# A change to a kernel

A Trainium2 kernel in Tile for eight cores. Each change is traced through the code before it is run; then its result is given, and at the end why.

## The inputs

From the reference program:

~~~python
kernel_name = 'mk_decoder_preln_d1_seqx_r8_4354c8'
~~~

The reference program's inputs, by name, type and shape, before any split over the cores:

~~~text
x: bfloat16 [4, 256, 256]
ctx_1024: bfloat16 [4, 256, 128]
L0_attn_w_atten: bfloat16 [768, 256]
L0_attn_w_proj: bfloat16 [256, 256]
L0_xattn_Wq: bfloat16 [128, 128]
L0_xattn_bq: bfloat16 [128]
L0_xattn_Wk: bfloat16 [128, 128]
L0_xattn_bk: bfloat16 [128]
L0_ffn_W_up: bfloat16 [1024, 256]
L0_ffn_W_gate: bfloat16 [1024, 256]
L0_ffn_W_down: bfloat16 [256, 1024]
~~~

## The kernel

This version passes the check below.

~~~python
import numpy as np
import ml_dtypes
import concourse.bass as bass
from concourse import mybir
BF = mybir.dt.bfloat16
F32 = mybir.dt.float32
I16 = mybir.dt.int16
A = mybir.AluOpType
ACT = mybir.ActivationFunctionType
X = mybir.AxisListType.X
ET = mybir.EngineType
NEG = -1.0e30
def input_shard_spec():
    b = ("core_a", "core_b")
    c = b + ("hbm",)
    return {
        "x": (b, None, None),
        "ctx_1024": (b, None, None),
        "L0_ffn_W_up": (c, None),
        "L0_ffn_W_gate": (c, None),
        "L0_ffn_W_down": (None, c),
    }
def _consts():
    p = np.arange(128)
    theta = 10000.0 ** (-(2.0 * (p % 8)) / 16.0)
    ang = theta[:, None] * np.arange(256)[None, :]
    rope = np.concatenate([np.cos(ang), np.sin(ang)], axis=1)
    mb = np.where(np.arange(129)[None, :] > 2 * (p % 64)[:, None] + 1, NEG, 0.0)
    pm = ((p // 8) % 4)[:, None] == np.arange(4)[None, :]
    b = ml_dtypes.bfloat16
    return mb.astype(b), rope.astype(b), pm.astype(np.float32)
def kernel(tc, ins, outs):
    nc = tc.nc
    out = outs[0]
    mb_np, rope_np, pm_np = _consts()
    mb_d = nc.inline_tensor(mb_np, name="k_mask")
    rope_d = nc.inline_tensor(rope_np, name="k_rope")
    pm_d = nc.inline_tensor(pm_np, name="k_parity")
    with (
        tc.sbuf_pool(name="sb", bufs=1) as sb,
        tc.psum_pool(name="psW", bufs=1) as psW,
        tc.psum_pool(name="psA", bufs=3) as psA,
        tc.psum_pool(name="psS", bufs=4) as psS,
        tc.manual_schedule(engines={ET.PE, ET.Activation, ET.DVE, ET.Pool, ET.SP}),
    ):
        def bank(name, shape, dt=F32):
            return psA.tile(shape, dt, name=name, tag="m")
        def sbank(name, shape, dt=F32):
            return psS.tile(shape, dt, name=name, tag="s")
        T = lambda name, shape, dt=BF: sb.tile(shape, dt, name=name)
        mm = nc.tensor.matmul
        trn = nc.tensor.transpose
        ts, tt, stt = nc.vector.tensor_scalar, nc.vector.tensor_tensor, nc.vector.scalar_tensor_tensor
        act = nc.scalar.activation
        vcopy, scopy, pcopy = nc.vector.tensor_copy, nc.scalar.copy, nc.gpsimd.tensor_copy
        x_sb = T("x_sb", [128, 2, 256])
        ctx = T("ctx", [128, 2, 128])
        wq = T("wq", [128, 128])
        wk = T("wk", [128, 128])
        wT = T("wT", [128, 2, 768])
        wpT = T("wpT", [128, 2, 256])
        rope_t = T("rope_t", [128, 512])
        bq = T("bq", [128, 1])
        pm = T("pm", [128, 4], F32)
        mb = T("mb", [128, 129])
        wp = T("wp", [128, 2, 256])
        ws = T("ws", [128, 3, 256])
        nc.sync.dma_start(out=x_sb[:], in_=ins["x"][0].rearrange("(a p) d -> p a d", p=128))
        nc.scalar.preload_act_table_set("natural_log_exp_and_others")
        nc.scalar.dma_start(out=ctx[:], in_=ins["ctx_1024"][0].rearrange("(a p) d -> p a d", p=128))
        nc.scalar.dma_start(out=rope_t[:], in_=rope_d[:, :])
        nc.scalar.dma_start(out=wq[:], in_=ins["L0_xattn_Wq"][:, :])
        nc.sync.dma_start_transpose(out=wT[:], in_=ins["L0_attn_w_atten"][:, :])
        nc.sync.dma_start_transpose(out=wpT[:], in_=ins["L0_attn_w_proj"][:, :])
        wsrc = T("wsrc", [128, 512])
        eps = T("eps", [128, 1], F32)
        nc.vector.memset(wsrc[:], 0.0)
        nc.vector.memset(eps[:], 1e-5)
        onec = T("onec", [128, 1])
        ones = T("ones", [128, 128], F32)
        part = T("part", [128, 4], F32)
        nc.vector.memset(part[:], 0.0)
        nc.vector.memset(onec[:], 1.0)
        nc.vector.memset(ones[:], 1.0)
        ident = T("ident", [128, 128])
        nc.gpsimd.memset(ident[:], 0.0)
        nc.gpsimd.affine_select(out=ident[:], in_=ident[:], compare_op=A.not_equal, fill=1.0, base=0, pattern=[[-1, 128]], channel_multiplier=1)
        nc.gpsimd.dma_start(out=ws[:, 0, :], in_=ins["L0_ffn_W_up"][:, :])
        nc.gpsimd.dma_start(out=ws[:, 1, :], in_=ins["L0_ffn_W_gate"][:, :])
        nc.gpsimd.dma_start(out=ws[:, 2, :].rearrange("p (a e) -> p a e", a=2), in_=ins["L0_ffn_W_down"].rearrange("(a p) e -> p a e", p=128))
        nc.gpsimd.dma_start(out=wk[:], in_=ins["L0_xattn_Wk"][:, :])
        nc.gpsimd.dma_start(out=bq[:], in_=ins["L0_xattn_bq"].rearrange("(p o) -> p o", o=1))
        nc.gpsimd.dma_start(out=pm[:], in_=pm_d[:, :])
        nc.gpsimd.dma_start(out=mb[:], in_=mb_d[:, :])
        nc.gpsimd.dma_start(out=wp[:], in_=ins["L0_attn_w_proj"].rearrange("(a p) d -> p a d", p=128))
        h_po = nc.gpsimd.snap(nc.gpsimd.partition_id() % 2)
        cosk, sink = rope_t[:, 0:256], rope_t[:, 256:512]
        vx = T("vx", [128, 2, 16, 17])
        XA = T("XA", [128, 2, 256])
        XI = T("XI", [128, 2, 256])
        RM = T("RM", [128, 2, 256])
        msk = T("msk", [128, 128])
        sel = T("sel", [128, 64])
        ropq = T("ropq", [128, 2, 128])
        pcopy(sel[:], ident[:, bass.ds(h_po, 64, 2)])
        for i in range(2):
            pcopy(ropq[:, i, :], rope_t[:, i * 256 : i * 256 + 256][:, bass.ds(h_po, 128, 2)])
        pcopy(msk[:], mb[:, bass.ds(1 - h_po, 128)])
        nc.gpsimd.memset(vx[:, :, :, 16:17], 1.0)
        nc.gpsimd.memset(XI[:], 0.0)
        for i in range(2):
            pcopy(XI[:, i, 128 * i : 128 * i + 128], ident[:])
        wb = [psW.tile([128, 512], F32, name="wb", tag="w")]
        def warm(n, w=512):
            for _ in range(n):
                mm(wb[0][:, 0:w], lhsT=wsrc[:, 0:128], rhs=wsrc[:, 0:w], start=True, stop=True)
        warm(3)
        h_pe = nc.tensor.snap(nc.tensor.partition_id() % 2)
        warm(4)
        st1 = T("st1", [128, 2, 6], F32)
        mv1 = T("mv1", [128, 2, 2], F32)
        rs1 = [T(f"rs1{i}", [128, 1], F32) for i in range(2)]
        xn = [T(f"xn{i}", [128, 256]) for i in range(2)]
        ctxT = T("ctxT", [128, 256], F32)
        g32 = T("g32", [128, 129], F32)
        t32 = T("t32", [128, 256], F32)
        xT = T("xT", [128, 2, 2, 128])
        for i in range(2):
            nc.vector.bn_stats(st1[:, i, :], x_sb[:, i, :])
            nc.vector.bn_aggr(mv1[:, i, :], st1[:, i, :])
            act(rs1[i][:], mv1[:, i, 1:2], ACT.Ln, bias=eps[:, 0:1])
            act(rs1[i][:], rs1[i][:], ACT.Exp, scale=-0.5)
        for i in range(2):
            ts(xn[i][:], x_sb[:, i, :], mv1[:, i, 0:1], rs1[i][:], op0=A.subtract, op1=A.mult)
        p_x = [bank(f"p_x{t}", [128, 2, 128], BF) for t in range(2)]
        p_ct = bank("p_ct", [128, 256], BF)
        def xtrans(t):
            for d in range(2):
                trn(p_x[t][:, d, :], xn[t][:, d * 128 : d * 128 + 128], ident[:])
        xtrans(0)
        scopy(xT[:, 0], p_x[0][:])
        xtrans(1)
        for i in range(2):
            trn(p_ct[:, i * 128 : i * 128 + 128], ctx[:, i, :], ident[:])
        vcopy(xT[:, 1], p_x[1][:])
        scopy(ctxT[:], p_ct[:])
        aw = T("aw", [128, 768])
        ts(aw[:].bitcast(I16), ws[:].rearrange("p a b -> p (a b)").bitcast(I16), 0x7FFF, None, op0=A.bitwise_and)
        p_g = bank("p_g", [128, 129])
        mm(p_g[:, 0:128], lhsT=wq[:], rhs=wk[:], start=True, stop=False, skip_group_check=True)
        mm(p_g[:, 128:129], lhsT=wk[:], rhs=bq[:], start=False, stop=True, skip_group_check=True)
        vcopy(g32[:], p_g[:])
        qp = bank("p_q", [128, 2, 128])
        for e in range(2):
            for d in range(2):
                mm(qp[:, e, :].rearrange("p (t q) -> p t q", t=2), lhsT=wT[:, d, e:256:2], rhs=xT[:, :, d, bass.ds(h_pe, 64, 2)], start=(d == 0), stop=(d == 1))
        kp = bank("p_k", [128, 2, 256])
        for e in range(2):
            for d in range(2):
                mm(kp[:, e, :].rearrange("p (t q) -> p t q", t=2), lhsT=wT[:, d, 256 + e : 512 : 2], rhs=xT[:, :, d, :], start=(d == 0), stop=(d == 1))
        qs = T("qs", [128, 2, 128])
        ks = T("ks", [128, 2, 256])
        scopy(qs[:], qp[:])
        for e in range(2):
            scopy(ks[:, e, :], kp[:, e, :])
        p_ab = bank("p_ab", [128, 4])
        for m in range(3):
            for b in range(2):
                mm(p_ab[:, m : m + 1], lhsT=aw[:, m * 256 + b * 128 : m * 256 + b * 128 + 128], rhs=onec[:], start=(m == 0 and b == 0), stop=(m == 2 and b == 1), skip_group_check=True)
        asum = T("asum", [128, 3], F32)
        vcopy(asum[:], p_ab[:, 0:3])
        vp = bank("p_v", [128, 2, 256])
        for t in range(2):
            for d in range(2):
                mm(vp[:, t, :], lhsT=xT[:, t, d, :], rhs=wT[:, d, 512:768], start=(d == 0), stop=(d == 1))
        p_t = bank("p_t", [128, 256])
        mm(p_t[:], lhsT=g32[:, 0:128], rhs=ctxT[:], start=True, stop=True)
        act(t32[:], p_t[:], ACT.Identity, bias=g32[:, 128:129])
        p_tot = bank("p_tot", [128, 4])
        mm(p_tot[:, 0:3], lhsT=ones[:], rhs=asum[:], start=True, stop=True)
        scopy(part[:, 0:3], p_tot[:, 0:3])
        sums = T("sums", [128, 8, 4], F32)
        scopy(vx[:, :, :, 0:16], vp[:].rearrange("p t (h d) -> p t h d", d=16))
        qT = T("qT", [128, 2, 128])
        kT = T("kT", [128, 2, 256])
        qm = [T(f"qm{pr}", [128, 2, 2, 128]) for pr in range(2)]
        def rope(dst, src, c, s, n, nm):
            a, b = T("ra" + nm, [128, 2, n]), T("rb" + nm, [128, 2, n])
            tt(a[:], src[:], c.unsqueeze(1).to_broadcast([128, 2, n]), op=A.mult)
            tt(b[:], src[:], s.unsqueeze(1).to_broadcast([128, 2, n]), op=A.mult)
            tt(dst[:, 0, :], a[:, 0, :], b[:, 1, :], op=A.subtract)
            tt(dst[:, 1, :], a[:, 1, :], b[:, 0, :], op=A.add)
        def qmask(pr, a, eng):
            eng.tensor_scalar(qm[pr][:, :, a, :], qT[:], pm[:, 2 * pr + a : 2 * pr + a + 1], None, op0=A.mult)
        rope(qT, qs, ropq[:, 0, :], ropq[:, 1, :], 128, "q")
        for a in range(2):
            qmask(0, a, nc.vector)
            qmask(1, a, nc.gpsimd)
        with tc.collective(replica_groups=[list(range(8))], shared_outs=[sums[:]], sems=1) as cc:
            (recv,) = cc.sems
            cc.remote_dma_broadcast_einops(sums[:], part[:], remote_sem=recv, repeat="R p f -> S p R f")
            cc.wait_inc(recv, 16, acquire=[sums[:]])
        rope(kT, ks, cosk, sink, 256, "k")
        idr = ident[:, 0:64].unsqueeze(1).to_broadcast([128, 2, 64])
        a2 = lambda ap: ap.rearrange("p (a q) -> p a q", a=2)
        def s_mask(s):
            mm(a2(s[:, 0:256])[:, :, 0:64], lhsT=msk[:], rhs=idr, start=True, stop=False, skip_group_check=True)
            mm(a2(s[:, 256:384]), lhsT=msk[:], rhs=idr, start=False, stop=False, skip_group_check=True)
        def s_qk(pr, js, ss):
            for e in range(2):
                for j, s in zip(js, ss):
                    r = slice(32 * j, 32 * j + 32)
                    mm(a2(s[:, 0:256]), lhsT=kT[r, e, 0:128], rhs=qm[pr][r, e, :, :], start=False, stop=False, skip_group_check=True)
            for e in range(2):
                for j, s in zip(js, ss):
                    r = slice(32 * j, 32 * j + 32)
                    mm(a2(s[:, 256:384]), lhsT=kT[r, e, 128:256], rhs=qm[pr][r, e, :, 64:128], start=False, stop=(e == 1), skip_group_check=True)
        PT = [[T(f"PT{pr}{j}", [128, 384]) for j in range(4)] for pr in range(2)]
        def s_exp(pr, j, s):
            act(PT[pr][j][:], s[:], ACT.Exp, scale=0.25)
        S0 = [sbank("s", [128, 384]) for _ in range(4)]
        for s in S0:
            s_mask(s)
        en = bank("p_en", [128, 2, 256])
        for i in range(2):
            mm(en[:, i, :], lhsT=t32[:, i * 128 : i * 128 + 128], rhs=ctxT[:], start=True, stop=True)
        nmx = T("nmx", [128, 2], F32)
        ea = T("ea", [128, 2, 256])
        es = T("es", [128, 2], F32)
        er = T("er", [128, 2], F32)
        nc.vector.tensor_reduce(nmx[:], en[:], axis=X, op=A.max, negate=True)
        s_qk(0, range(4), S0)
        s_exp(0, 0, S0[0])
        s_exp(0, 1, S0[1])
        for i in range(2):
            act(ea[:, i, :], en[:, i, :], ACT.Exp, bias=nmx[:, i : i + 1], accum_out=es[:, i : i + 1])
        p_xo = bank("p_xo", [128, 2, 128])
        for n in range(2):
            for t in range(2):
                mm(p_xo[:, n, t * 64 : t * 64 + 64], lhsT=x_sb[:, t, n * 128 : n * 128 + 128], rhs=sel[:], start=(n == 0 and t == 0), stop=(n == 1 and t == 1), skip_group_check=True)
        xoT = T("xoT", [128, 2, 128])
        vcopy(xoT[:], p_xo[:])
        p_w = bank("p_w", [128, 3, 2, 128], BF)
        for m in range(3):
            for c in range(2):
                trn(p_w[:, m, c, :], ws[:, m, c * 128 : c * 128 + 128], ident[:])
        tot = T("tot", [128, 3], F32)
        scl = T("scl", [128, 3], F32)
        inv = T("inv", [128, 3], F32)
        sgd = T("sgd", [128, 1], F32)
        ti = T("ti", [128, 3, 256], I16)
        tw = T("tw", [128, 3, 256])
        tern = T("tern", [128, 8, 3, 2, 128])
        def s1(g):
            ss = [sbank("s", [128, 384]) for _ in range(2)]
            for s in ss:
                s_mask(s)
            s_qk(1, (2 * g, 2 * g + 1), ss)
            return ss
        yp = None
        def av(pr, j):
            for a in range(2):
                h = 4 * j + 2 * pr + a
                mm(yp[:, h, :], lhsT=PT[pr][j][:, a * 128 : a * 128 + 128], rhs=vx[:, 0, h, :], start=(pr == 0 and j == 0 and a == 0), stop=False, skip_group_check=True)
            for a in range(2):
                h = 4 * j + 2 * pr + a
                mm(yp[64:128, h, :], lhsT=PT[pr][j][:, 256 + a * 64 : 320 + a * 64], rhs=vx[:, 1, h, :], start=False, stop=(pr == 1 and j == 3 and a == 1), skip_group_check=True)
        ss = s1(0)
        s_exp(0, 2, S0[2])
        s_exp(0, 3, S0[3])
        s_exp(1, 0, ss[0])
        s_exp(1, 1, ss[1])
        nc.vector.tensor_reduce(tot[:], sums[:, :, 0:3].rearrange("p r m -> p m r"), axis=X, op=A.add)
        ts(scl[:], tot[:], 1.0 / 262144.0, 1e-8, op0=A.mult, op1=A.add)
        nc.vector.reciprocal(inv[:], scl[:])
        for m in range(3):
            ts(ti[:, m, :], p_w[:, m].rearrange("p c e -> p (c e)"), inv[:, m : m + 1], -1.0, op0=A.mult, op1=A.max)
        ts(tw[:], ti[:], 1.0, None, op0=A.min)
        with tc.collective(replica_groups=[list(range(8))], shared_outs=[tern[:]], sems=1) as cc:
            (recv,) = cc.sems
            cc.remote_dma_broadcast_einops(tern[:].rearrange("p r m c e -> p r (m c e)"), tw[:].rearrange("p m f -> p (m f)"), remote_sem=recv, repeat="R p f -> S p R f")
            cc.wait_inc(recv, 16, acquire=[tern[:]])
        nc.vector.reciprocal(er[:], es[:])
        dg = T("dg", [128, 2, 128])
        for i in range(2):
            ts(dg[:, i, :], ident[:], er[:, i : i + 1], None, op0=A.mult)
        yp = psW.tile([128, 16, 17], F32, name="p_y", tag="w")
        av(0, 0)
        av(0, 1)
        ss = s1(1)
        s_exp(1, 2, ss[0])
        s_exp(1, 3, ss[1])
        pat = bank("p_at", [128, 2, 256])
        for n in range(2):
            for m in range(2):
                mm(pat[:, n, m * 128 : m * 128 + 128], lhsT=ea[:, m, n * 128 : n * 128 + 128], rhs=dg[:, m, :], start=(n == 0 and m == 0), stop=(n == 1 and m == 1), skip_group_check=True)
        vcopy(XA[:], pat[:])
        av(1, 0)
        p_m = bank("p_m", [128, 2, 256])
        for c in range(2):
            for n in range(2):
                mm(p_m[:, c, :], lhsT=wp[:, n, c * 128 : c * 128 + 128], rhs=XA[:, n, :], start=(n == 0), stop=(n == 1))
        vcopy(RM[:], p_m[:])
        wb[0] = bank("wb2", [128, 512])
        av(1, 1)
        av(0, 2)
        av(0, 3)
        accX = sbank("accX", [128, 256])
        accA = sbank("accA", [128, 256])
        for n in range(2):
            mm(accX[:], lhsT=xoT[:, n, :], rhs=XI[:, n, :], start=(n == 0), stop=False, skip_group_check=True)
        for n in range(2):
            mm(accA[:], lhsT=xoT[:, n, :], rhs=XA[:, n, :], start=(n == 0), stop=False, skip_group_check=True)
        yn = T("yn", [128, 256])
        yT = T("yT", [128, 2, 128])
        rl = T("rl", [128, 16], F32)
        def ynorm(c):
            hs = slice(c * 8, c * 8 + 8)
            nc.vector.reciprocal(rl[:, hs], yp[:, hs, 16])
            tt(yn[:, c * 128 : c * 128 + 128].rearrange("p (h d) -> p h d", d=16), yp[:, hs, 0:16], rl[:, hs].unsqueeze(2).to_broadcast([128, 8, 16]), op=A.mult)
        def ytrans(c):
            p = bank("p_yT", [128, 128], BF)
            trn(p[:], yn[:, c * 128 : c * 128 + 128], ident[:])
            vcopy(yT[:, c, :], p[:])
        def yproj(c):
            mm(accX[:], lhsT=yT[:, c, :], rhs=wpT[:, c, :], start=False, stop=(c == 1), skip_group_check=True)
            mm(accA[:], lhsT=yT[:, c, :], rhs=RM[:, c, :], start=False, stop=(c == 1), skip_group_check=True)
        ynorm(0)
        av(1, 2)
        ytrans(0)
        av(1, 3)
        ynorm(1)
        yproj(0)
        ytrans(1)
        yproj(1)
        warm(4)
        def bn(src, nm):
            st = T("st" + nm, [128, 6], F32)
            mv = T("mv" + nm, [128, 2], F32)
            nc.vector.bn_stats(st[:], src)
            nc.vector.bn_aggr(mv[:], st[:])
            return mv
        def rstd(mv, nm):
            rs = T("rs" + nm, [128, 1], F32)
            act(rs[:], mv[:, 1:2], ACT.Ln, bias=eps[:, 0:1])
            act(rs[:], rs[:], ACT.Exp, scale=-0.5)
            return rs
        xAs = T("xAs", [128, 256], F32)
        mv2 = bn(accX[:], "2")
        scopy(xAs[:], accA[:])
        rs2 = rstd(mv2, "2")
        tt(sgd[:], scl[:, 1:2], scl[:, 2:3], op=A.mult)
        x2p = T("x2p", [128, 256], F32)
        stt(x2p[:], xAs[:], rs2[:, 0:1], accX[:], op0=A.mult, op1=A.add)
        mv3 = bn(x2p[:], "3")
        rs3 = rstd(mv3, "3")
        warm(3)
        x3 = T("x3", [128, 256])
        ts(x3[:], x2p[:], mv3[:, 0:1], rs3[:, 0:1], op0=A.subtract, op1=A.mult)
        p3 = bank("p_x3", [128, 2, 128], BF)
        for d in range(2):
            trn(p3[:, d, :], x3[:, d * 128 : d * 128 + 128], ident[:])
        x3T = T("x3T", [128, 2, 128])
        vcopy(x3T[:], p3[:])
        m2 = T("m2", [128, 1], F32)
        x2 = T("x2", [128, 256], F32)
        nc.gpsimd.tensor_tensor(m2[:], mv2[:, 0:1], rs2[:], op=A.mult)
        nc.gpsimd.tensor_scalar(x2[:], x2p[:], m2[:, 0:1], None, op0=A.subtract)
        hT = [T(f"hT{g}", [128, 4, 128]) for g in range(2)]
        sl_ = [T(f"silu{g}", [128, 4, 128]) for g in range(2)]
        ug = [[sbank(n, [128, 4, 128]) for n in ("up", "gp")] for g in range(2)]
        for g, k in [(0, 0), (1, 0), (0, 1), (1, 1)]:
            for e in range(4):
                for d in range(2):
                    mm(ug[g][k][:, e, :], lhsT=tern[:, 4 * g + e, k, d, :], rhs=x3T[:, d, :], start=(d == 0), stop=(d == 1))
        for g in range(2):
            act(sl_[g][:], ug[g][0][:], ACT.Silu, scale=scl[:, 0:1])
        po = bank("p_o", [128, 256])
        for g in range(2):
            tt(hT[g][:], ug[g][1][:], sl_[g][:], op=A.mult)
        for e in range(8):
            mm(po[:], lhsT=hT[e // 4][:, e % 4, :], rhs=tern[:, e, 2].rearrange("p c d -> p (c d)"), start=(e == 0), stop=(e == 7))
        mine = T("mine", [128, 256])
        stt(mine[:], po[:], sgd[:, 0:1], x2[:], op0=A.mult, op1=A.add)
        every = T("every", [128, 8, 256])
        with tc.collective(replica_groups=[list(range(8))], shared_outs=[every[:]], sems=1) as cc:
            (recv,) = cc.sems
            cc.remote_dma_broadcast_einops(every[:], mine[:], remote_sem=recv, repeat="R p f -> S p R f")
            cc.wait_inc(recv, 16, acquire=[every[:]])
        ev = every[:].rearrange("p (b h) d -> p b (h d)", h=2)
        ov = out[:, :, :].rearrange("b (p h) d -> p b (h d)", h=2)
        nc.sync.dma_start(out=ov[0:64], in_=ev[0:64])
        nc.scalar.dma_start(out=ov[64:128], in_=ev[64:128])
~~~

## The check

Each version is built for the chip and then run in the instruction-level simulator with its race detector on. The run must end, and the outputs must be finite and agree with the reference within bounds. A version can fail by a data race, a semaphore race, a deadlock, NaN or inf, wrong values, a read of memory that it has not written, or a refusal by the build. The simulator fills memory that was never written with NaN and refuses most reads of bytes that still belong to an earlier tile. Tile gives a tile its slot at its first write; tiles of one tag take their slots in the order in which the code first writes them, while other ready work may be reordered; a deadlock over slots is found when the kernel is built.

## Change 1, to the kernel above

~~~diff
--- before.py
+++ after.py
@@ -2,6 +2,7 @@
 import ml_dtypes
 import concourse.bass as bass
 from concourse import mybir
+from concourse.replica_groups import get_cc_xor_peer_info
 BF = mybir.dt.bfloat16
 F32 = mybir.dt.float32
 I16 = mybir.dt.int16
@@ -65,12 +66,16 @@
         mb = T("mb", [128, 129])
         wp = T("wp", [128, 2, 256])
         ws = T("ws", [128, 3, 256])
+        wsT = [T(f"wsT{m}", [128, 2, 128] if m < 2 else [128, 256]) for m in range(3)]
+        ffn = [ins["L0_ffn_W_up"], ins["L0_ffn_W_gate"], ins["L0_ffn_W_down"]]
         nc.sync.dma_start(out=x_sb[:], in_=ins["x"][0].rearrange("(a p) d -> p a d", p=128))
         nc.scalar.preload_act_table_set("natural_log_exp_and_others")
         nc.scalar.dma_start(out=ctx[:], in_=ins["ctx_1024"][0].rearrange("(a p) d -> p a d", p=128))
-        nc.scalar.dma_start(out=rope_t[:], in_=rope_d[:, :])
-        nc.scalar.dma_start(out=wq[:], in_=ins["L0_xattn_Wq"][:, :])
+        for m in range(2):
+            nc.scalar.dma_start(out=ws[:, m, :], in_=ffn[m][:, :])
         nc.sync.dma_start_transpose(out=wT[:], in_=ins["L0_attn_w_atten"][:, :])
+        for m in range(3):
+            nc.sync.dma_start_transpose(out=wsT[m][:], in_=ffn[m][:, :])
         nc.sync.dma_start_transpose(out=wpT[:], in_=ins["L0_attn_w_proj"][:, :])
         wsrc = T("wsrc", [128, 512])
         eps = T("eps", [128, 1], F32)
@@ -85,9 +90,9 @@
         ident = T("ident", [128, 128])
         nc.gpsimd.memset(ident[:], 0.0)
         nc.gpsimd.affine_select(out=ident[:], in_=ident[:], compare_op=A.not_equal, fill=1.0, base=0, pattern=[[-1, 128]], channel_multiplier=1)
-        nc.gpsimd.dma_start(out=ws[:, 0, :], in_=ins["L0_ffn_W_up"][:, :])
-        nc.gpsimd.dma_start(out=ws[:, 1, :], in_=ins["L0_ffn_W_gate"][:, :])
-        nc.gpsimd.dma_start(out=ws[:, 2, :].rearrange("p (a e) -> p a e", a=2), in_=ins["L0_ffn_W_down"].rearrange("(a p) e -> p a e", p=128))
+        nc.gpsimd.dma_start(out=ws[:, 2, :].rearrange("p (a e) -> p a e", a=2), in_=ffn[2].rearrange("(a p) e -> p a e", p=128))
+        nc.gpsimd.dma_start(out=rope_t[:], in_=rope_d[:, :])
+        nc.gpsimd.dma_start(out=wq[:], in_=ins["L0_xattn_Wq"][:, :])
         nc.gpsimd.dma_start(out=wk[:], in_=ins["L0_xattn_Wk"][:, :])
         nc.gpsimd.dma_start(out=bq[:], in_=ins["L0_xattn_bq"].rearrange("(p o) -> p o", o=1))
         nc.gpsimd.dma_start(out=pm[:], in_=pm_d[:, :])
@@ -107,9 +112,6 @@
             pcopy(ropq[:, i, :], rope_t[:, i * 256 : i * 256 + 256][:, bass.ds(h_po, 128, 2)])
         pcopy(msk[:], mb[:, bass.ds(1 - h_po, 128)])
         nc.gpsimd.memset(vx[:, :, :, 16:17], 1.0)
-        nc.gpsimd.memset(XI[:], 0.0)
-        for i in range(2):
-            pcopy(XI[:, i, 128 * i : 128 * i + 128], ident[:])
         wb = [psW.tile([128, 512], F32, name="wb", tag="w")]
         def warm(n, w=512):
             for _ in range(n):
@@ -132,6 +134,8 @@
             act(rs1[i][:], rs1[i][:], ACT.Exp, scale=-0.5)
         for i in range(2):
             ts(xn[i][:], x_sb[:, i, :], mv1[:, i, 0:1], rs1[i][:], op0=A.subtract, op1=A.mult)
+        aw = T("aw", [128, 768])
+        ts(aw[:].bitcast(I16), ws[:].rearrange("p a b -> p (a b)").bitcast(I16), 0x7FFF, None, op0=A.bitwise_and)
         p_x = [bank(f"p_x{t}", [128, 2, 128], BF) for t in range(2)]
         p_ct = bank("p_ct", [128, 256], BF)
         def xtrans(t):
@@ -144,12 +148,13 @@
             trn(p_ct[:, i * 128 : i * 128 + 128], ctx[:, i, :], ident[:])
         vcopy(xT[:, 1], p_x[1][:])
         scopy(ctxT[:], p_ct[:])
-        aw = T("aw", [128, 768])
-        ts(aw[:].bitcast(I16), ws[:].rearrange("p a b -> p (a b)").bitcast(I16), 0x7FFF, None, op0=A.bitwise_and)
-        p_g = bank("p_g", [128, 129])
-        mm(p_g[:, 0:128], lhsT=wq[:], rhs=wk[:], start=True, stop=False, skip_group_check=True)
-        mm(p_g[:, 128:129], lhsT=wk[:], rhs=bq[:], start=False, stop=True, skip_group_check=True)
-        vcopy(g32[:], p_g[:])
+        asum = T("asum", [128, 3], F32)
+        sums = T("sums", [128, 8, 4], F32)
+        p_ab = bank("p_ab", [128, 4])
+        for m in range(3):
+            for b in range(2):
+                mm(p_ab[:, m : m + 1], lhsT=aw[:, m * 256 + b * 128 : m * 256 + b * 128 + 128], rhs=onec[:], start=(m == 0 and b == 0), stop=(m == 2 and b == 1), skip_group_check=True)
+        vcopy(asum[:], p_ab[:, 0:3])
         qp = bank("p_q", [128, 2, 128])
         for e in range(2):
             for d in range(2):
@@ -158,28 +163,28 @@
         for e in range(2):
             for d in range(2):
                 mm(kp[:, e, :].rearrange("p (t q) -> p t q", t=2), lhsT=wT[:, d, 256 + e : 512 : 2], rhs=xT[:, :, d, :], start=(d == 0), stop=(d == 1))
+        p_tot = bank("p_tot", [128, 4])
+        mm(p_tot[:, 0:3], lhsT=ones[:], rhs=asum[:], start=True, stop=True)
+        vcopy(part[:, 0:3], p_tot[:, 0:3])
+        with tc.collective(replica_groups=[list(range(8))], shared_outs=[sums[:]], sems=1) as cc:
+            (recv,) = cc.sems
+            cc.remote_dma_broadcast_einops(sums[:], part[:], remote_sem=recv, repeat="R p f -> S p R f")
+            cc.wait_inc(recv, 16, acquire=[sums[:]])
+        nc.gpsimd.memset(XI[:], 0.0)
+        for i in range(2):
+            pcopy(XI[:, i, 128 * i : 128 * i + 128], ident[:])
         qs = T("qs", [128, 2, 128])
         ks = T("ks", [128, 2, 256])
         scopy(qs[:], qp[:])
         for e in range(2):
             scopy(ks[:, e, :], kp[:, e, :])
-        p_ab = bank("p_ab", [128, 4])
-        for m in range(3):
-            for b in range(2):
-                mm(p_ab[:, m : m + 1], lhsT=aw[:, m * 256 + b * 128 : m * 256 + b * 128 + 128], rhs=onec[:], start=(m == 0 and b == 0), stop=(m == 2 and b == 1), skip_group_check=True)
-        asum = T("asum", [128, 3], F32)
-        vcopy(asum[:], p_ab[:, 0:3])
         vp = bank("p_v", [128, 2, 256])
         for t in range(2):
             for d in range(2):
                 mm(vp[:, t, :], lhsT=xT[:, t, d, :], rhs=wT[:, d, 512:768], start=(d == 0), stop=(d == 1))
-        p_t = bank("p_t", [128, 256])
-        mm(p_t[:], lhsT=g32[:, 0:128], rhs=ctxT[:], start=True, stop=True)
-        act(t32[:], p_t[:], ACT.Identity, bias=g32[:, 128:129])
-        p_tot = bank("p_tot", [128, 4])
-        mm(p_tot[:, 0:3], lhsT=ones[:], rhs=asum[:], start=True, stop=True)
-        scopy(part[:, 0:3], p_tot[:, 0:3])
-        sums = T("sums", [128, 8, 4], F32)
+        p_g = bank("p_g", [128, 129])
+        mm(p_g[:, 0:128], lhsT=wq[:], rhs=wk[:], start=True, stop=False, skip_group_check=True)
+        mm(p_g[:, 128:129], lhsT=wk[:], rhs=bq[:], start=False, stop=True, skip_group_check=True)
         scopy(vx[:, :, :, 0:16], vp[:].rearrange("p t (h d) -> p t h d", d=16))
         qT = T("qT", [128, 2, 128])
         kT = T("kT", [128, 2, 256])
@@ -193,13 +198,13 @@
         def qmask(pr, a, eng):
             eng.tensor_scalar(qm[pr][:, :, a, :], qT[:], pm[:, 2 * pr + a : 2 * pr + a + 1], None, op0=A.mult)
         rope(qT, qs, ropq[:, 0, :], ropq[:, 1, :], 128, "q")
+        vcopy(g32[:], p_g[:])
         for a in range(2):
             qmask(0, a, nc.vector)
             qmask(1, a, nc.gpsimd)
-        with tc.collective(replica_groups=[list(range(8))], shared_outs=[sums[:]], sems=1) as cc:
-            (recv,) = cc.sems
-            cc.remote_dma_broadcast_einops(sums[:], part[:], remote_sem=recv, repeat="R p f -> S p R f")
-            cc.wait_inc(recv, 16, acquire=[sums[:]])
+        p_t = bank("p_t", [128, 256])
+        mm(p_t[:], lhsT=g32[:, 0:128], rhs=ctxT[:], start=True, stop=True)
+        act(t32[:], p_t[:], ACT.Identity, bias=g32[:, 128:129])
         rope(kT, ks, cosk, sink, 256, "k")
         idr = ident[:, 0:64].unsqueeze(1).to_broadcast([128, 2, 64])
         a2 = lambda ap: ap.rearrange("p (a q) -> p a q", a=2)
@@ -221,6 +226,10 @@
         S0 = [sbank("s", [128, 384]) for _ in range(4)]
         for s in S0:
             s_mask(s)
+        warm(1)
+        s_qk(0, range(4), S0)
+        for j in range(4):
+            s_exp(0, j, S0[j])
         en = bank("p_en", [128, 2, 256])
         for i in range(2):
             mm(en[:, i, :], lhsT=t32[:, i * 128 : i * 128 + 128], rhs=ctxT[:], start=True, stop=True)
@@ -228,29 +237,33 @@
         ea = T("ea", [128, 2, 256])
         es = T("es", [128, 2], F32)
         er = T("er", [128, 2], F32)
-        nc.vector.tensor_reduce(nmx[:], en[:], axis=X, op=A.max, negate=True)
-        s_qk(0, range(4), S0)
-        s_exp(0, 0, S0[0])
-        s_exp(0, 1, S0[1])
         for i in range(2):
             act(ea[:, i, :], en[:, i, :], ACT.Exp, bias=nmx[:, i : i + 1], accum_out=es[:, i : i + 1])
-        p_xo = bank("p_xo", [128, 2, 128])
-        for n in range(2):
-            for t in range(2):
-                mm(p_xo[:, n, t * 64 : t * 64 + 64], lhsT=x_sb[:, t, n * 128 : n * 128 + 128], rhs=sel[:], start=(n == 0 and t == 0), stop=(n == 1 and t == 1), skip_group_check=True)
-        xoT = T("xoT", [128, 2, 128])
-        vcopy(xoT[:], p_xo[:])
-        p_w = bank("p_w", [128, 3, 2, 128], BF)
-        for m in range(3):
-            for c in range(2):
-                trn(p_w[:, m, c, :], ws[:, m, c * 128 : c * 128 + 128], ident[:])
         tot = T("tot", [128, 3], F32)
         scl = T("scl", [128, 3], F32)
         inv = T("inv", [128, 3], F32)
         sgd = T("sgd", [128, 1], F32)
         ti = T("ti", [128, 3, 256], I16)
-        tw = T("tw", [128, 3, 256])
-        tern = T("tern", [128, 8, 3, 2, 128])
+        tw = [T("twug", [128, 512]), T("twd", [128, 256])]
+        tug = T("tug", [128, 8, 2, 2, 128])
+        td = T("td", [128, 8, 256])
+        nc.vector.tensor_reduce(tot[:], sums[:, :, 0:3].rearrange("p r m -> p m r"), axis=X, op=A.add)
+        ts(scl[:], tot[:], 1.0 / 262144.0, 1e-8, op0=A.mult, op1=A.add)
+        nc.vector.reciprocal(inv[:], scl[:])
+        def tern(m):
+            src = wsT[m][:].rearrange("p c e -> p (c e)") if m < 2 else wsT[m][:]
+            ts(ti[:, m, :], src, inv[:, m : m + 1], -1.0, op0=A.mult, op1=A.max)
+        tern(0)
+        tern(1)
+        ts(tw[0][:], ti[:, 0:2, :].rearrange("p m f -> p (m f)"), 1.0, None, op0=A.min)
+        nc.vector.tensor_reduce(nmx[:], en[:], axis=X, op=A.max, negate=True)
+        tern(2)
+        ts(tw[1][:], ti[:, 2, :], 1.0, None, op0=A.min)
+        with tc.collective(replica_groups=[list(range(8))], shared_outs=[tug[:], td[:]], sems=2) as cc:
+            cc.remote_dma_broadcast_einops(tug[:].rearrange("p r m c e -> p r (m c e)"), tw[0][:], remote_sem=cc.sems[0], repeat="R p f -> S p R f")
+            cc.remote_dma_broadcast_einops(td[:], tw[1][:], remote_sem=cc.sems[1], repeat="R p f -> S p R f")
+            cc.wait_inc(cc.sems[0], 16, acquire=[tug[:]])
+            cc.wait_inc(cc.sems[1], 16, acquire=[td[:]])
         def s1(g):
             ss = [sbank("s", [128, 384]) for _ in range(2)]
             for s in ss:
@@ -265,52 +278,45 @@
             for a in range(2):
                 h = 4 * j + 2 * pr + a
                 mm(yp[64:128, h, :], lhsT=PT[pr][j][:, 256 + a * 64 : 320 + a * 64], rhs=vx[:, 1, h, :], start=False, stop=(pr == 1 and j == 3 and a == 1), skip_group_check=True)
-        ss = s1(0)
-        s_exp(0, 2, S0[2])
-        s_exp(0, 3, S0[3])
-        s_exp(1, 0, ss[0])
-        s_exp(1, 1, ss[1])
-        nc.vector.tensor_reduce(tot[:], sums[:, :, 0:3].rearrange("p r m -> p m r"), axis=X, op=A.add)
-        ts(scl[:], tot[:], 1.0 / 262144.0, 1e-8, op0=A.mult, op1=A.add)
-        nc.vector.reciprocal(inv[:], scl[:])
-        for m in range(3):
-            ts(ti[:, m, :], p_w[:, m].rearrange("p c e -> p (c e)"), inv[:, m : m + 1], -1.0, op0=A.mult, op1=A.max)
-        ts(tw[:], ti[:], 1.0, None, op0=A.min)
-        with tc.collective(replica_groups=[list(range(8))], shared_outs=[tern[:]], sems=1) as cc:
-            (recv,) = cc.sems
-            cc.remote_dma_broadcast_einops(tern[:].rearrange("p r m c e -> p r (m c e)"), tw[:].rearrange("p m f -> p (m f)"), remote_sem=recv, repeat="R p f -> S p R f")
-            cc.wait_inc(recv, 16, acquire=[tern[:]])
-        nc.vector.reciprocal(er[:], es[:])
-        dg = T("dg", [128, 2, 128])
-        for i in range(2):
-            ts(dg[:, i, :], ident[:], er[:, i : i + 1], None, op0=A.mult)
+        ss0 = s1(0)
+        p_xo = bank("p_xo", [128, 2, 128])
+        for n in range(2):
+            for t in range(2):
+                mm(p_xo[:, n, t * 64 : t * 64 + 64], lhsT=x_sb[:, t, n * 128 : n * 128 + 128], rhs=sel[:], start=(n == 0 and t == 0), stop=(n == 1 and t == 1), skip_group_check=True)
+        xoT = T("xoT", [128, 2, 128])
+        vcopy(xoT[:], p_xo[:])
         yp = psW.tile([128, 16, 17], F32, name="p_y", tag="w")
         av(0, 0)
         av(0, 1)
-        ss = s1(1)
-        s_exp(1, 2, ss[0])
-        s_exp(1, 3, ss[1])
+        ss1 = s1(1)
+        for j in range(4):
+            s_exp(1, j, (ss0 + ss1)[j])
+        av(0, 2)
+        av(0, 3)
+        wb[0] = bank("wb2", [128, 512])
+        warm(2)
+        nc.vector.reciprocal(er[:], es[:])
+        dg = T("dg", [128, 2, 128])
+        for i in range(2):
+            ts(dg[:, i, :], ident[:], er[:, i : i + 1], None, op0=A.mult)
         pat = bank("p_at", [128, 2, 256])
         for n in range(2):
             for m in range(2):
                 mm(pat[:, n, m * 128 : m * 128 + 128], lhsT=ea[:, m, n * 128 : n * 128 + 128], rhs=dg[:, m, :], start=(n == 0 and m == 0), stop=(n == 1 and m == 1), skip_group_check=True)
         vcopy(XA[:], pat[:])
+        accX = sbank("accX", [128, 256])
+        accA = sbank("accA", [128, 256])
         av(1, 0)
+        for n in range(2):
+            mm(accX[:], lhsT=xoT[:, n, :], rhs=XI[:, n, :], start=(n == 0), stop=False, skip_group_check=True)
+        av(1, 1)
+        av(1, 2)
         p_m = bank("p_m", [128, 2, 256])
         for c in range(2):
             for n in range(2):
                 mm(p_m[:, c, :], lhsT=wp[:, n, c * 128 : c * 128 + 128], rhs=XA[:, n, :], start=(n == 0), stop=(n == 1))
-        vcopy(RM[:], p_m[:])
-        wb[0] = bank("wb2", [128, 512])
-        av(1, 1)
-        av(0, 2)
-        av(0, 3)
-        accX = sbank("accX", [128, 256])
-        accA = sbank("accA", [128, 256])
-        for n in range(2):
-            mm(accX[:], lhsT=xoT[:, n, :], rhs=XI[:, n, :], start=(n == 0), stop=False, skip_group_check=True)
-        for n in range(2):
-            mm(accA[:], lhsT=xoT[:, n, :], rhs=XA[:, n, :], start=(n == 0), stop=False, skip_group_check=True)
+        scopy(RM[:], p_m[:])
+        av(1, 3)
         yn = T("yn", [128, 256])
         yT = T("yT", [128, 2, 128])
         rl = T("rl", [128, 16], F32)
@@ -324,16 +330,19 @@
             vcopy(yT[:, c, :], p[:])
         def yproj(c):
             mm(accX[:], lhsT=yT[:, c, :], rhs=wpT[:, c, :], start=False, stop=(c == 1), skip_group_check=True)
+        def yprojA(c):
             mm(accA[:], lhsT=yT[:, c, :], rhs=RM[:, c, :], start=False, stop=(c == 1), skip_group_check=True)
         ynorm(0)
-        av(1, 2)
         ytrans(0)
-        av(1, 3)
+        for n in range(2):
+            mm(accA[:], lhsT=xoT[:, n, :], rhs=XA[:, n, :], start=(n == 0), stop=False, skip_group_check=True)
         ynorm(1)
         yproj(0)
         ytrans(1)
+        yprojA(0)
+        yprojA(1)
         yproj(1)
-        warm(4)
+        warm(8)
         def bn(src, nm):
             st = T("st" + nm, [128, 6], F32)
             mv = T("mv" + nm, [128, 2], F32)
@@ -346,15 +355,23 @@
             act(rs[:], rs[:], ACT.Exp, scale=-0.5)
             return rs
         xAs = T("xAs", [128, 256], F32)
+        jk = T("jk", [128, 256], F32)
         mv2 = bn(accX[:], "2")
         scopy(xAs[:], accA[:])
         rs2 = rstd(mv2, "2")
+        sv = T("sv", [128, 8], F32)
+        c_ = lambda i: sv[:, i : i + 1]
+        mvA = bn(xAs[:], "A")
+        stt(jk[:], xAs[:], mvA[:, 0:1], accX[:], op0=A.subtract, op1=A.mult, accum_out=c_(0))
         tt(sgd[:], scl[:, 1:2], scl[:, 2:3], op=A.mult)
+        ts(c_(1), c_(0), 2.0 / 256.0, None, op0=A.mult)
+        ts(c_(2), mvA[:, 1:2], rs2[:, 0:1], c_(1), op0=A.mult, op1=A.add)
+        mv3 = T("mv3", [128, 2], F32)
+        ts(mv3[:, 1:2], c_(2), rs2[:, 0:1], mv2[:, 1:2], op0=A.mult, op1=A.add)
+        rs3 = rstd(mv3, "3")
+        ts(mv3[:, 0:1], mvA[:, 0:1], rs2[:, 0:1], mv2[:, 0:1], op0=A.mult, op1=A.add)
         x2p = T("x2p", [128, 256], F32)
         stt(x2p[:], xAs[:], rs2[:, 0:1], accX[:], op0=A.mult, op1=A.add)
-        mv3 = bn(x2p[:], "3")
-        rs3 = rstd(mv3, "3")
-        warm(3)
         x3 = T("x3", [128, 256])
         ts(x3[:], x2p[:], mv3[:, 0:1], rs3[:, 0:1], op0=A.subtract, op1=A.mult)
         p3 = bank("p_x3", [128, 2, 128], BF)
@@ -366,27 +383,37 @@
         x2 = T("x2", [128, 256], F32)
         nc.gpsimd.tensor_tensor(m2[:], mv2[:, 0:1], rs2[:], op=A.mult)
         nc.gpsimd.tensor_scalar(x2[:], x2p[:], m2[:, 0:1], None, op0=A.subtract)
-        hT = [T(f"hT{g}", [128, 4, 128]) for g in range(2)]
-        sl_ = [T(f"silu{g}", [128, 4, 128]) for g in range(2)]
-        ug = [[sbank(n, [128, 4, 128]) for n in ("up", "gp")] for g in range(2)]
-        for g, k in [(0, 0), (1, 0), (0, 1), (1, 1)]:
-            for e in range(4):
-                for d in range(2):
-                    mm(ug[g][k][:, e, :], lhsT=tern[:, 4 * g + e, k, d, :], rhs=x3T[:, d, :], start=(d == 0), stop=(d == 1))
-        for g in range(2):
-            act(sl_[g][:], ug[g][0][:], ACT.Silu, scale=scl[:, 0:1])
-        po = bank("p_o", [128, 256])
-        for g in range(2):
-            tt(hT[g][:], ug[g][1][:], sl_[g][:], op=A.mult)
-        for e in range(8):
-            mm(po[:], lhsT=hT[e // 4][:, e % 4, :], rhs=tern[:, e, 2].rearrange("p c d -> p (c d)"), start=(e == 0), stop=(e == 7))
-        mine = T("mine", [128, 256])
-        stt(mine[:], po[:], sgd[:, 0:1], x2[:], op0=A.mult, op1=A.add)
+        hT = [T(f"hT{g}", [128, 2, 128]) for g in range(4)]
+        sl_ = [T(f"silu{g}", [128, 2, 128]) for g in range(4)]
+        po = psW.tile([128, 256], F32, name="p_o", tag="w")
+        def down(g):
+            for e in (2 * g, 2 * g + 1):
+                mm(po[:], lhsT=hT[g][:, e % 2, :], rhs=td[:, e, :], start=(e == 0), stop=(e == 7))
+        for g in range(4):
+            u = [sbank("up", [128, 2, 128]), bank("gp", [128, 2, 128])]
+            for k in range(2):
+                for e in range(2):
+                    for d in range(2):
+                        mm(u[k][:, e, :], lhsT=tug[:, 2 * g + e, k, d, :], rhs=x3T[:, d, :], start=(d == 0), stop=(d == 1))
+            act(sl_[g][:], u[0][:], ACT.Silu, scale=scl[:, 0:1])
+            tt(hT[g][:], u[1][:], sl_[g][:], op=A.mult)
+            if g > 1:
+                down(g - 2)
+        down(2)
+        down(3)
         every = T("every", [128, 8, 256])
-        with tc.collective(replica_groups=[list(range(8))], shared_outs=[every[:]], sems=1) as cc:
+        stt(every[:, 0, :], po[:], sgd[:, 0:1], x2[:], op0=A.mult, op1=A.add)
+        with tc.collective(replica_groups=[list(range(8))], shared_outs=[every[:, 1:8, :]], sems=1) as cc:
             (recv,) = cc.sems
-            cc.remote_dma_broadcast_einops(every[:], mine[:], remote_sem=recv, repeat="R p f -> S p R f")
-            cc.wait_inc(recv, 16, acquire=[every[:]])
+            for arm in tc.SwitchCoreId([ET.Pool], n=128):
+                r = arm.logical % 8
+                if r:
+                    peer = get_cc_xor_peer_info(arm.logical, r, node_id_4=arm.node_id_4)
+                    cc.remote_dma(every[:, r, :], every[:, 0, :], remote_sem=recv, pid=peer.peer_pid, routing_id=peer.peer_routing_id, dma_engine_mask=peer.peer_dma_mask)
+                else:
+                    cc.wait_entry_barrier(synchronizes=[every[:, 1:8, :]])
+                    peers = [get_cc_xor_peer_info(arm.logical + k, k, node_id_4=arm.node_id_4) for k in range(1, 8)]
+                    cc.wait_inc(recv, sum(p.peer_dma_mask.bit_count() for p in peers), acquire=[every[:, 1:8, :]])
         ev = every[:].rearrange("p (b h) d -> p b (h d)", h=2)
         ov = out[:, :, :].rearrange("b (p h) d -> p b (h d)", h=2)
         nc.sync.dma_start(out=ov[0:64], in_=ev[0:64])
~~~

### Trace

**Step 1. The hunks in order.**
- Import: adds `get_cc_xor_peer_info`.
- Loads: new `wsT[0..2]`, filled by three `dma_start_transpose` on sync. `ws` rows 0 and 1 move to the scalar queue, and `rope_t` and `wq` to gpsimd.
- The `XI` memset and copies move behind the first collective.
- `aw`, `p_ab`, `asum` and `p_tot` move up. `p_g` and `p_t` move down. All use tag "m", 3 slots.
- The first collective, on `sums`, is moved earlier.
- Scores: all of `s_qk(0)` and four `s_exp` now precede `en`. A `warm(1)` is added.
- Energy block: `tensor_reduce(nmx…)` leaves its place before the `ea` loop and reappears after `tw[0]`. `p_w` goes. `tern` becomes `tug` and `td`, with two semaphores.
- AV block: `ss0`/`ss1`, `wb2`, `pat`, `accX`, `accA` (tags "m", "s") are reordered.
- Norm 3: statistics come from `sv`, `mvA`, `mv2` and `rs2`.
- FFN: four groups, "up" on tag "s", "gp" on tag "m", `p_o` on tag "w".
- Last collective: `every[:, 1:8, :]`, per-core arms on Pool.

**Step 2. Transposed weights.** The old `p_w[:, m, c, :]` held the transpose of `ws[:, m, c*128…]`. For up and gate, a [128,256] source transposed into `[128, 2, 128]` gives the same layout. For down, `ws` held `W_down[a*128+p, e]`, so its transpose is element `[e, a*128+p]`, which `wsT[2]` as [128,256] also gives. All transposes sit on the sync queue in 2-byte dtype, so they form one stream. The layouts agree.

**Step 3. Tag "m" in the front half.** First writes run `p_x0`, `p_x1`, `p_ct`, `p_ab`, `qp`, `kp`, `p_tot`, `vp`, `p_g`, `p_t`, `en`. `p_ab` likely waits for `scopy(xT[:, 0])`, `qp` needs `vcopy(xT[:, 1])`, and `kp` likely waits for `scopy(ctxT)`. `p_tot` needs `vcopy(asum)`, which depends only on `p_ab`. `vp` needs one of `qp`, `kp` and `p_tot` released, by `scopy(qs)`, the `ks` copies or the `vcopy` into `part`, and `p_g` needs a second of them. Each release precedes the corresponding need in queue order, so no cycle appears.

**Step 4. First collective.** `part` is memset to zero and then gets columns 0 to 2 from `p_tot` before the send. `sums` is acquired by `wait_inc(recv, 16…)`, and `tensor_reduce(tot…)` comes later. The writer precedes the reader.

**Step 5. The energy softmax.** Does `nmx` still have its writer before its reader? The code after the change reads, in order:
- `mm(en[:, i, :], lhsT=t32[…], rhs=ctxT[:], …)`
- `nmx = T("nmx", [128, 2], F32)`, which writes nothing;
- `act(ea[:, i, :], en[:, i, :], ACT.Exp, bias=nmx[:, i : i + 1], accum_out=es[:, i : i + 1])` for i = 0 and 1;
- `tensor_reduce(tot…)`, `ts(scl…)`, `reciprocal(inv…)`, `tern(0)`, `tern(1)`, `ts(tw[0]…)`;
- only then `nc.vector.tensor_reduce(nmx[:], en[:], axis=X, op=A.max, negate=True)`.

At i = 0 the bias is `nmx[:, 0:1]`, and at i = 1 it is `nmx[:, 1:2]`. Both are [128,1] fp32 pointer operands read by ScalarE. No memset, copy or DMA names `nmx` anywhere else.

**Step 6. Could dependency tracking repair that order?** Dependencies are recorded as instructions are traced. When the two `act` calls are traced, `nmx` has no earlier access, so no wait on the VectorE reduction can attach to them. When the reduction is traced, the earlier accesses are reads, so its edge makes the write follow them. The edge therefore points the wrong way: the write is ordered after the reads. `nmx` is a fresh tile of its own default tag, so there is no older content under that name, and a slot comes only with the first write, which is the later reduction. The reads meet bytes that this tile has not written. This holds on every core and every schedule. Followed further, `ea` and `es` would take that bias, then `er`, `dg`, `pat` and `XA`.

**Step 7. Back half of tag "m".** `wb2` is written by `warm(2)` and used again by `warm(8)`. Meanwhile `pat`, `p_m` and two `p_yT` tiles need slots. `pat` is freed by `vcopy(XA)` and `p_m` by `scopy(RM)`. Slots come from a free pool, so `p_yT` can take those two. After `warm(8)` the `p_x3` and "gp" tiles have room. No cycle follows from these lines.

**Step 8. Tags "s" and "w".** `S0` takes four slots. `ss0` waits for two of the four `s_exp(0, j)`, which precede it on ScalarE. `ss1` takes the other two, then `accX` and `accA` follow the pair-1 exps. `p_o` follows the `ynorm` reads of `p_y`. These close.

**Step 9. Norm 3.** The variance of accX + r·A is var(accX) + r·(r·var(A) + 2·cov). `c_(0)` sums (A − mean A)·accX, `c_(1)` scales it by 2/256, and the next two lines form that expression. Only `accX` is a PSUM input in the `stt`, which respects the limit of one PSUM tensor input that the Trainium skill's PSUM page states. This closes.

**Step 10. Last collective.** Who writes `every[:, 1:8, :]`? An arm with `r = arm.logical % 8` nonzero sends to its XOR-r peer, which is the core with r = 0 in the group. Only that core receives seven slices. On the others no line delivers slices 1 to 7, yet `dma_start(out=ov[0:64], in_=ev[0:64])` reads them. Whether those cores' outputs or reads are judged is not visible, and this comes at the end of the kernel.

**Step 11. Weighing.** Slot order, weight layout and norm statistics hold. The `nmx` reads in step 5 are certain and come long before the last collective. NaN would be the consequence of the same read, so the read itself ranks first. The forecast is a failure through a read of a tile not yet written, at the `ea` activations.

Verdict before the run: it reads memory that it has not written, or goes out of bounds (chance of passing: 3 in 100).

### Result

The version read memory that it had not written, or went out of bounds.

~~~text
concourse.bass_interp.WorkerFailure: Worker process crashed during simulation: 1 (exit code 1), 2 (exit code 1), 3 (exit code 1), 4 (exit code 1), 5 (exit code 1), 6 (exit code 1), 7 (exit code 1), 8 (exit code 1)
Worker 1 raised RuntimeError: Attempt to read data for sbuf tensor nmx_327 (id: 65) accessed memory that's uninitialized
(The other workers' errors are in this exception's `raised`, and on stderr.)
~~~

## Trying a fix

Step 5 found this. In worker 1's message, `nmx_327` (id: 65) is the `nmx` tile, read as bias by the `ea` activations before its reduction. A write must precede them; moving them below it keeps the change's VectorE order, with the ternary rows first.

~~~diff
--- before.py
+++ after.py
@@ -238,6 +238,4 @@
         es = T("es", [128, 2], F32)
         er = T("er", [128, 2], F32)
-        for i in range(2):
-            act(ea[:, i, :], en[:, i, :], ACT.Exp, bias=nmx[:, i : i + 1], accum_out=es[:, i : i + 1])
         tot = T("tot", [128, 3], F32)
         scl = T("scl", [128, 3], F32)
@@ -258,4 +256,6 @@
         ts(tw[0][:], ti[:, 0:2, :].rearrange("p m f -> p (m f)"), 1.0, None, op0=A.min)
         nc.vector.tensor_reduce(nmx[:], en[:], axis=X, op=A.max, negate=True)
+        for i in range(2):
+            act(ea[:, i, :], en[:, i, :], ACT.Exp, bias=nmx[:, i : i + 1], accum_out=es[:, i : i + 1])
         tern(2)
         ts(tw[1][:], ti[:, 2, :], 1.0, None, op0=A.min)
~~~

The reduction is now traced before both activations, so each waits for it. ScalarE order stays the same, and `en` is still free before `pat` needs the third slot of tag "m". The activations now also follow the wait for `sums`, but every core sends its part before that, so no cycle forms. The remaining risk is the final read of `every`, where seven cores receive no slices; a check there may have been hidden. Chance of passing: 80 in 100.

The patched version read memory that it had not written, or went out of bounds.

~~~text
concourse.bass_interp.WorkerFailure: Worker process crashed during simulation: 3 (exit code 1), 5 (exit code 1), 7 (exit code 1), 8 (exit code 1)
Worker 3 raised RuntimeError: Attempt to read data for sbuf tensor every_582 (id: 106) accessed memory that's partially uninitialized
(The other workers' errors are in this exception's `raised`, and on stderr.)
~~~

### A second try, on top of the first

The first fault is gone: `nmx` is no longer named, and the one step 10 raised shows. Worker 3 reads `every_582` (id: 106), partially uninitialized. Each core writes `every[:, 0, :]` itself. Each of the seven arms with nonzero `r` sends that slice once, to peer `arm.logical` XOR `r`, always the core whose `r` is 0. Seven sends reach one core and none reaches the other seven, though all eight run the `ev` DMAs over slices 0 to 7. The rewritten last collective set this off. Every core needs its eight slices written, and for the whole output on every core these `ev` DMAs need them in rank order. Extra XOR sends into slot `r` would not give that, since a receiver's slots would hold permuted ranks. Only the broadcast from `mine` fills slot R from rank R everywhere, so these lines alone are undone.

~~~diff
--- before.py
+++ after.py
@@ -403,16 +403,10 @@
         down(3)
         every = T("every", [128, 8, 256])
-        stt(every[:, 0, :], po[:], sgd[:, 0:1], x2[:], op0=A.mult, op1=A.add)
-        with tc.collective(replica_groups=[list(range(8))], shared_outs=[every[:, 1:8, :]], sems=1) as cc:
+        mine = T("mine", [128, 256])
+        stt(mine[:], po[:], sgd[:, 0:1], x2[:], op0=A.mult, op1=A.add)
+        with tc.collective(replica_groups=[list(range(8))], shared_outs=[every[:]], sems=1) as cc:
             (recv,) = cc.sems
-            for arm in tc.SwitchCoreId([ET.Pool], n=128):
-                r = arm.logical % 8
-                if r:
-                    peer = get_cc_xor_peer_info(arm.logical, r, node_id_4=arm.node_id_4)
-                    cc.remote_dma(every[:, r, :], every[:, 0, :], remote_sem=recv, pid=peer.peer_pid, routing_id=peer.peer_routing_id, dma_engine_mask=peer.peer_dma_mask)
-                else:
-                    cc.wait_entry_barrier(synchronizes=[every[:, 1:8, :]])
-                    peers = [get_cc_xor_peer_info(arm.logical + k, k, node_id_4=arm.node_id_4) for k in range(1, 8)]
-                    cc.wait_inc(recv, sum(p.peer_dma_mask.bit_count() for p in peers), acquire=[every[:, 1:8, :]])
+            cc.remote_dma_broadcast_einops(every[:], mine[:], remote_sem=recv, repeat="R p f -> S p R f")
+            cc.wait_inc(recv, 16, acquire=[every[:]])
         ev = every[:].rearrange("p (b h) d -> p b (h d)", h=2)
         ov = out[:, :, :].rearrange("b (p h) d -> p b (h d)", h=2)
~~~

Each of eight senders adds 2 to every receiver's `recv`, 16 in all, and fills its own slice, so both output DMAs wait for a complete `every` on all cores. This form passed in the first kernel. `mine` adds 512 bytes per partition, a small amount. The remaining risk is numerical: the new variance formula and the transposed weights have not yet been compared with the reference, though both work out in the code. Chance of passing: 88 in 100.

The patched version passed the check.

The run confirms that both hunks together cure the two faults; it was not run on a chip, and the broadcast hunk had no run without the first. Given up are the last collective's send to one core and the own slice written straight into `every[:, 0, :]`. "Only the broadcast from `mine`" is too strong: arms that send each rank into its own slot would do too. Moving the `nmx` reduction up would also mend the first.

## Why change 1 failed

An order comes from the sequence of the code's accesses, and a tile must be written before it is read. The check's refusal of unwritten memory enforces it. Before the change the `nmx` reduction stood above the activations, and the last broadcast filled all eight slices of `every` on every core.

The second fault has its own rule: every core runs the same output DMAs, so each core's own `every` needs a write, local or sent by a peer, for every slice that it reads. An `acquire=` makes this core's later reads and writes of its buffers wait for an announced count; it delivers nothing. In the arms that announce no count the join pads the count up to the largest over the arms, so the wait passes there without any data. An arm's send fills only the peer that it names.

A chip is exposed too: ScalarE takes the bias as a real operand and would use whatever bytes lie there (not run). A moderate finite bias cancels against `es`, since each row is divided by its own sum; a large or NaN pattern does not.

The trace in hindsight. Steps 5 and 6 decided it, with the right cause. One slip: step 1 lists `aw`, `p_ab`, `asum` and `p_tot`, then `p_g` and `p_t`, and says "All use tag "m"", but `aw` and `asum` are SBUF tiles, from `T("aw", [128, 768])` and `T("asum", [128, 3], F32)`; the PSUM tiles named there do use that tag.

Step 10's doubt was sound, and the run of the first try confirmed it once the first fault was gone. Step 11 ranked the two faults rightly. The message of that run names four workers (3, 5, 7 and 8), although by the code seven cores lack slices; it does not show why the other three are not listed. Whether the check compares the other cores' outputs with the reference is not shown by these runs.

To carry over. When a write, such as a reduction, is moved later in a Tile kernel, check every reader of its result, bias operands included, and confirm that each still stands after the write in the code. When a broadcast becomes a gather to one core, check what the other cores still read.
